# Bank assignment of four PSUM jobs, the path that produces the cross-query remainder, ScalarE order within a tick, and the wait before the first MLP transpose back

A Trainium2 kernel in raw Bass, reviewed for correctness before it was run.

## The reference

~~~python
import numpy as np
import jax
import jax.numpy as jnp
def _softmax(x, axis=-1):
    return jax.nn.softmax(x, axis=axis)
def _gelu(x):
    return jax.nn.gelu(x, approximate=True)
def _silu(x):
    return jax.nn.silu(x)
def _sigmoid(x):
    return jax.nn.sigmoid(x)
def _layernorm(x, axis=-1, eps=1e-05):
    m = jnp.mean(x, axis=axis, keepdims=True)
    v = jnp.var(x, axis=axis, keepdims=True)
    return (x - m) / jnp.sqrt(v + eps)
def _scatter_add(tgt, idx, src, axis=0):
    return tgt.at[idx].add(src)
def _segment_sum(src, seg, n):
    return jax.ops.segment_sum(src, seg, n)
kernel_name = 'mk_pixart_seq_d1_seqx_r8_355142'
def setup_inputs(seed: int=0):
    np.random.seed(seed)
    _w = jnp.asarray
    def _rec_inputs():
        import jax
        import jax.numpy as jnp
        _rk = jax.random.key(seed)
        x = -0.0002928 + 1 * jax.random.normal(jax.random.fold_in(_rk, 1), (32, 128, 128), jnp.float32)
        _lenS = 128 - jax.random.randint(jax.random.fold_in(_rk, 7), (32,), 0, max(1, 128 // 4) + 1, jnp.int32)
        _lenS2 = 77 - jax.random.randint(jax.random.fold_in(_rk, 8), (32,), 0, max(1, 77 // 4) + 1, jnp.int32)
        cond_1024 = 0.0061147 + 1.02565 * jax.random.normal(jax.random.fold_in(_rk, 11), (32, 128), jnp.float32)
        _ctx_1024P = jax.random.normal(jax.random.fold_in(_rk, 12), (32, 16, 128), jnp.float32)
        _ctx_1024c = jax.random.dirichlet(jax.random.fold_in(_rk, 512), 0.3 * jnp.ones((16,), jnp.float32), (32, 77))
        _ctx_1024t = jnp.einsum('bsk,bkd->bsd', _ctx_1024c, _ctx_1024P)
        _ctx_1024t = _ctx_1024t * jax.lax.rsqrt(jnp.mean(jnp.square(_ctx_1024t)) + 1e-12) * 0.953939
        ctx_1024 = -0.00265004 + 0.998804 * (_ctx_1024t + 0.3 * jax.random.normal(jax.random.fold_in(_rk, 612), (32, 77, 128), jnp.float32))
        return (x, cond_1024, ctx_1024)
    x, cond_1024, ctx_1024 = _rec_inputs()
    def _L0_xcond_setup():
        import jax, jax.numpy as jnp
        import numpy as np
        LN_EPS = 1e-06
        def _ln(x):
            mu = jnp.mean(x, axis=-1, keepdims=True)
            var = jnp.var(x, axis=-1, keepdims=True)
            return (x - mu) * jax.lax.rsqrt(var + LN_EPS)
        key = jax.random.key(seed)
        H, NH = (128, 16)
        B, N, S = (4, 128, 77)
        MLP = int(H * 4.0)
        ks = jax.random.split(key, 20)
        s = 1.0 / np.sqrt(H)
        return {'x': jax.random.normal(ks[0], (B, N, H), jnp.float32), 'c': jax.random.normal(ks[1], (B, H), jnp.float32), 'context': jax.random.normal(ks[2], (B, S, H), jnp.float32), 'W_mod': jax.random.normal(ks[3], (H, 6 * H), jnp.float32) * s, 'b_mod': jnp.zeros((6 * H,), jnp.float32), 'W_qkv': jax.random.normal(ks[4], (H, 3 * H), jnp.float32) * s, 'b_qkv': jnp.zeros((3 * H,), jnp.float32), 'W_proj': jax.random.normal(ks[5], (H, H), jnp.float32) * s, 'b_proj': jnp.zeros((H,), jnp.float32), 'W_qc': jax.random.normal(ks[6], (H, H), jnp.float32) * s, 'b_qc': jnp.zeros((H,), jnp.float32), 'W_kvc': jax.random.normal(ks[7], (H, 2 * H), jnp.float32) * s, 'b_kvc': jnp.zeros((2 * H,), jnp.float32), 'W_cproj': jax.random.normal(ks[8], (H, H), jnp.float32) * s, 'b_cproj': jnp.zeros((H,), jnp.float32), 'W_mlp1': jax.random.normal(ks[9], (H, MLP), jnp.float32) * s, 'b_mlp1': jnp.zeros((MLP,), jnp.float32), 'W_mlp2': jax.random.normal(ks[10], (MLP, H), jnp.float32) * (1.0 / np.sqrt(MLP)), 'b_mlp2': jnp.zeros((H,), jnp.float32)}
    _L0_xcond_all = _L0_xcond_setup()
    _L0_xcond_in = {k: v for k, v in _L0_xcond_all.items() if k in ('W_mod', 'b_mod', 'W_qkv', 'b_qkv', 'W_proj', 'b_proj', 'W_qc', 'b_qc', 'W_kvc', 'b_kvc', 'W_cproj', 'b_cproj', 'W_mlp1', 'b_mlp1', 'W_mlp2', 'b_mlp2')}
    del _L0_xcond_all
    return {'x': x, 'cond_1024': cond_1024, 'ctx_1024': ctx_1024, 'L0_xcond_W_mod': _L0_xcond_in['W_mod'], 'L0_xcond_b_mod': _L0_xcond_in['b_mod'], 'L0_xcond_W_qkv': _L0_xcond_in['W_qkv'], 'L0_xcond_b_qkv': _L0_xcond_in['b_qkv'], 'L0_xcond_W_proj': _L0_xcond_in['W_proj'], 'L0_xcond_b_proj': _L0_xcond_in['b_proj'], 'L0_xcond_W_qc': _L0_xcond_in['W_qc'], 'L0_xcond_b_qc': _L0_xcond_in['b_qc'], 'L0_xcond_W_kvc': _L0_xcond_in['W_kvc'], 'L0_xcond_b_kvc': _L0_xcond_in['b_kvc'], 'L0_xcond_W_cproj': _L0_xcond_in['W_cproj'], 'L0_xcond_b_cproj': _L0_xcond_in['b_cproj'], 'L0_xcond_W_mlp1': _L0_xcond_in['W_mlp1'], 'L0_xcond_b_mlp1': _L0_xcond_in['b_mlp1'], 'L0_xcond_W_mlp2': _L0_xcond_in['W_mlp2'], 'L0_xcond_b_mlp2': _L0_xcond_in['b_mlp2']}
def reference(x, cond_1024, ctx_1024, L0_xcond_W_mod, L0_xcond_b_mod, L0_xcond_W_qkv, L0_xcond_b_qkv, L0_xcond_W_proj, L0_xcond_b_proj, L0_xcond_W_qc, L0_xcond_b_qc, L0_xcond_W_kvc, L0_xcond_b_kvc, L0_xcond_W_cproj, L0_xcond_b_cproj, L0_xcond_W_mlp1, L0_xcond_b_mlp1, L0_xcond_W_mlp2, L0_xcond_b_mlp2):
    import jax
    import jax.numpy as jnp
    def _L0_xcond_ref(x, c, context, W_mod, b_mod, W_qkv, b_qkv, W_proj, b_proj, W_qc, b_qc, W_kvc, b_kvc, W_cproj, b_cproj, W_mlp1, b_mlp1, W_mlp2, b_mlp2):
        import jax, jax.numpy as jnp
        import numpy as np
        LN_EPS = 1e-06
        def _ln(x):
            mu = jnp.mean(x, axis=-1, keepdims=True)
            var = jnp.var(x, axis=-1, keepdims=True)
            return (x - mu) * jax.lax.rsqrt(var + LN_EPS)
        B, N, H = x.shape
        NH = 16
        hd = H // NH
        scale = hd ** (-0.5)
        c_proj = jax.nn.silu(c) @ W_mod + b_mod
        shift_a, scale_a, gate_a, shift_m, scale_m, gate_m = jnp.split(c_proj, 6, axis=-1)
        def modulate(t, shift, sc):
            return t * (1 + sc[:, None]) + shift[:, None]
        x_norm = modulate(_ln(x), shift_a, scale_a)
        qkv = x_norm @ W_qkv + b_qkv
        q, k, v = jnp.split(qkv, 3, axis=-1)
        q = q.reshape(B, N, NH, hd).transpose(0, 2, 1, 3)
        k = k.reshape(B, N, NH, hd).transpose(0, 2, 1, 3)
        v = v.reshape(B, N, NH, hd).transpose(0, 2, 1, 3)
        attn_w = jax.nn.softmax(jnp.einsum('bhqd,bhkd->bhqk', q, k) * scale, axis=-1)
        attn_out = jnp.einsum('bhqk,bhkd->bhqd', attn_w, v)
        attn_out = attn_out.transpose(0, 2, 1, 3).reshape(B, N, H)
        attn_out = attn_out @ W_proj + b_proj
        x = x + gate_a[:, None] * attn_out
        S = context.shape[1]
        q_c = _ln(x) @ W_qc + b_qc
        kv_c = _ln(context) @ W_kvc + b_kvc
        k_c, v_c = jnp.split(kv_c, 2, axis=-1)
        q_c = q_c.reshape(B, N, NH, hd).transpose(0, 2, 1, 3)
        k_c = k_c.reshape(B, S, NH, hd).transpose(0, 2, 1, 3)
        v_c = v_c.reshape(B, S, NH, hd).transpose(0, 2, 1, 3)
        c_attn_w = jax.nn.softmax(jnp.einsum('bhqd,bhsd->bhqs', q_c, k_c) * scale, axis=-1)
        c_attn_out = jnp.einsum('bhqs,bhsd->bhqd', c_attn_w, v_c)
        c_attn_out = c_attn_out.transpose(0, 2, 1, 3).reshape(B, N, H)
        c_attn_out = c_attn_out @ W_cproj + b_cproj
        x = x + c_attn_out
        x_norm2 = modulate(_ln(x), shift_m, scale_m)
        h = jax.nn.gelu(x_norm2 @ W_mlp1 + b_mlp1)
        h = h @ W_mlp2 + b_mlp2
        x = x + gate_m[:, None] * h
        return x
    x = _L0_xcond_ref(x, cond_1024, ctx_1024, L0_xcond_W_mod, L0_xcond_b_mod, L0_xcond_W_qkv, L0_xcond_b_qkv, L0_xcond_W_proj, L0_xcond_b_proj, L0_xcond_W_qc, L0_xcond_b_qc, L0_xcond_W_kvc, L0_xcond_b_kvc, L0_xcond_W_cproj, L0_xcond_b_cproj, L0_xcond_W_mlp1, L0_xcond_b_mlp1, L0_xcond_W_mlp2, L0_xcond_b_mlp2)
    return x
_drawn_inputs = setup_inputs
def setup_inputs(seed=0):
    import zlib
    import numpy as np
    out = dict(_drawn_inputs(seed))
    spreads = {'L0_xcond_b_mod': (0.0, 0.1),
     'L0_xcond_b_qkv': (0.0, 0.1),
     'L0_xcond_b_proj': (0.0, 0.1),
     'L0_xcond_b_qc': (0.0, 0.493),
     'L0_xcond_b_kvc': (0.0, 0.1),
     'L0_xcond_b_cproj': (0.0, 0.1),
     'L0_xcond_b_mlp1': (0.0, 0.1),
     'L0_xcond_b_mlp2': (0.0, 0.1)}
    factors = {}
    for name, (base, spread) in spreads.items():
        noise = np.random.default_rng([zlib.crc32(name.encode()), seed]).standard_normal(out[name].shape)
        drawn = base * np.exp(spread * noise) if base else spread * noise
        out[name] = jnp.asarray(drawn.astype(out[name].dtype))
    for name, factor in factors.items():
        out[name] = (out[name] * factor).astype(out[name].dtype)
    return out
~~~

## The kernel before

This version failed with a data race:

~~~text
PsumBankConflict: PSUM bank conflict (core 0): PE WRITE(ps7) and the earlier DVE READ(ps7) both use PSUM bank 7, partitions 0-31, and nothing orders them: the earlier instruction is DVE instruction #872 and engine PE is only synchronized with DVE instructions through #871. Two engines may not access one 2048-byte PSUM bank within the same 32-partition quadrant at the same time, reads included and whether or not their bytes overlap (here partitions 0-127 on DVE and 0-127 on PE): the bank is one single-ported RAM per partition and the hardware does not arbitrate. On trn2 the NEFF runs to completion and NRT reports TRAINIUM_NC_ERROR_TYPE_PSUM_COLLISION (NRT_EXEC_COMPLETED_WITH_ERR, code 1004), a colliding read can return corrupted data and a colliding Activation or DVE write is mostly dropped; measured for every pairing of a PE write, an Activation read or write and a DVE read or write in one block, clean across quadrants and across banks. Order the two with a semaphore wait, or put them on different banks. (neuron-cc's scheduler fences such pairs, in a pass concourse does not run; Tile serializes the accesses to each PSUM bank.)
Prior Instruction I-1875 : DVE TensorTensor wait:S[projc_ps]>=16 out=[dt.float32@xs_set+3840:[[4096, 128], [1, 256]]] in=[dt.float32@xs_set+3840:[[4096, 128], [1, 256]], dt.float32@ps7_set:[[512, 128], [1, 256]]] op=AluOpType.add  update:S[x2_set]++1
[cut]
~~~

Parts that the change does not touch are left out, as marked.

~~~python
from contextlib import ExitStack
import concourse.bass as bass
from concourse import mybir
B, T, C = 32, 128, 128
H, D = 16, 8
S = 77
F = 512
G = 2
NPAIR = B // G
GT, GS = G * T, G * S
NF = F // 128
MG = 4
NGRP = B // MG
NU = 8
TICKS = 2 * NU
EPS = 1e-6
SCALE = float(D) ** -0.5
COMBOS = [(0, 0), (0, 1), (0, 2), (1, 0), (1, 1), (2, 0)]
NCMB = len(COMBOS)
ZROW = D * NCMB
MROW = 126
def self_max(t):
    return ("here", t) if t < NU else None
def self_exp(t):
    return ("here", t - NU) if t >= NU else None
def self_pv(t):
    return ("here", t - NU - 1) if t > NU else ("back1", NU - 1) if t == 0 else None
def cross_max(t):
    return ("back2", t - NU) if t >= NU else None
def cross_exp(t):
    return ("back3", t) if t < NU else None
def cross_pv(t):
    return ("back3", t - 1) if 1 <= t <= NU else None
def ring(*streams):
    return [(n, *f(t)) for t in range(TICKS) for n, f in streams if f(t)]
MAX_RING = ring(("self", self_max), ("cross", cross_max))
EXP_RING = ring(("self", self_exp), ("cross", cross_exp))
MISC = [("max_c1", "back3", 0), ("o_t", "back1", 1), ("ctx_t", "back1", 0), ("x_t", "ahead", 0),
        ("ob_t", "back1", 1), ("max_s0", "here", 0), ("qk", "ahead", 1), ("proj", "back1", 0), ("v", "ahead", 1),
        ("y_t", "back1", 0), ("max_s1", "here", 1), ("oc_t", "back3", 1), ("kv_c", "back1", 0), ("obc_t", "back3", 1),
        ("max_c0", "back2", 1), ("x1_t", "back1", 0), ("proj_c", "back3", 1), ("q_c", "back1", 0)]
BANK = {name: bank for name, _, bank in MISC}
class Pair:
    def __init__(self, i, k):
        self.i, self.k = i, k
        self.n = 2 * i + k
        self.par = k % 2
        self.turn = i + k // 2
    def exists(self):
        return not isinstance(self.n, int) or 0 <= self.n < NPAIR
    def first(self, m=1):
        return isinstance(self.n, int) and self.n < m
    def shift(self, d):
        return Pair(self.i, self.k + d)
class Slot:
    def __init__(self, i, k):
        here = Pair(i, k)
        self.pairs = {"far": here.shift(2), "ahead": here.shift(1), "here": here,
                      "back1": here.shift(-1), "back2": here.shift(-2), "back3": here.shift(-3)}
        self.i, self.k = i, k
    def pair(self, whose):
        p = self.pairs[whose]
        return p if p.exists() else None
    def unit(self, use):
        return (self.pair(use[0]), use[1]) if use and self.pair(use[0]) else None
    def last(self, n=0):
# ... lines 67 to 69 left out
    def bank_before(self, uses, stream, u):
        at = next(n for n, (name, _, unit) in enumerate(uses) if (name, unit) == (stream, u))
        bank, slot = at % 2, self
        for _ in range(3 * len(uses)):
            at -= 2
            if at < 0:
                slot, at = slot.before(), at + len(uses)
            name, whose, unit = uses[at]
            if slot.pairs[whose].exists():
                return bank, (name, slot.pairs[whose], unit)
        return bank, None
    def job_before(self, name):
        names = [m[0] for m in MISC]
        slot, at = self, names.index(name)
        for _ in range(4 * len(MISC)):
# ... lines 85 to 87 left out
            job, whose, bank = MISC[at]
            if bank == BANK[name] and slot.pairs[whose].exists():
                return job, slot.pairs[whose]
        return None
FIRST_SLOT, LAST_SLOT = -2, NPAIR + 2
LOOP = (2, (NPAIR - 2) // 2)
# ... lines 94 to 101 left out
def block_kernel(nc, x, cond, ctx, w_mod, b_mod, w_qkv, b_qkv, w_proj, b_proj, w_qc, b_qc, w_kvc, b_kvc,
                 w_cproj, b_cproj, w_mlp1, b_mlp1, w_mlp2, b_mlp2, out):
    f32, bf16 = mybir.dt.float32, mybir.dt.bfloat16
    ALU, ACT, AX = mybir.AluOpType, mybir.ActivationFunctionType, mybir.AxisListType
    es = ExitStack()
    with es:
        def sb(name, shape, dt=f32):
            return es.enter_context(nc.sbuf_tensor(name, shape, dt))
# ... lines 110 to 112 left out
        def sem(name):
            sems[name] = es.enter_context(nc.semaphore(name))
# ... lines 115 to 127 left out
        bmod_sb = sb("bmod_sb", [C, 6])
        bdh = sb("bdh", [C, 4])
        bv_sb = sb("bv_sb", [C, 2])
        bo_sb = sb("bo_sb", [C, 3])
# ... lines 132 to 140 left out
        gb_m = sb("gb_m", [C, B])
        eps_sb = sb("eps_sb", [128, MG])
        mhalf = sb("mhalf", [128, MG])
        qk_st = pairbuf("qk_st", [128, H, 2, GT], bf16)
        qkc_st = pairbuf("qkc_st", [128, H, 2, GT], bf16)
        v_m = pairbuf("v_m", [T, G, H, 32])
        vc_m = pairbuf("vc_m", [T, G, H, 32])
        ln = {}
        for kind, rows in (("x", T), ("ctx", S), ("x1", T)):
            ln[kind] = dict(rows=rows, stats=sb(f"{kind}_stats", [rows, G, 6]), mv=sb(f"{kind}_mv", [rows, G, 2]),
                            ve=sb(f"{kind}_ve", [rows, G]), rstd=sb(f"{kind}_rstd", [rows, G]),
                            xn=sb(f"{kind}_n", [rows, G, C]))
        xmT = sb("xmT", [C, GT])
        cT = sb("cT", [C, GS])
        x1T = sb("x1T", [C, GT])
        qkp = sb("qkp", [C, 2, 3, GT], bf16)
        qkcp = sb("qkcp", [C, 2, 3, GT], bf16)
        qkr = sb("qkr", [C, 2, GT])
        kcx = sb("kcx", [C, GS])
        qcr = sb("qcr", [C, GT])
        kcr = sb("kcr", [C, GS])
        mx = sb("mx", [T, G, H])
        mxc = sb("mxc", [T, G, H])
        nm = sb("nm", [T, G, 2, H], bf16)
        nmc = sb("nmc", [T, G, 2, H], bf16)
        nmT = sb("nmT", [2 * H, G, T], bf16)
        nmcT = sb("nmcT", [2 * H, G, T], bf16)
        p_s = [sb(f"p_s{i}", [T, 4, T]) for i in range(2)]
        p_c = [sb(f"p_c{i}", [T, 4, T]) for i in range(2)]
        att = {}
        for kind in ("s", "c"):
            att[kind] = dict(sum=sb(f"{kind}_sum", [128, G, 2, T]),
                             rden=sb(f"{kind}_rden", [T, 2 * G, 8]),
                             o=sb(f"{kind}_o", [T, 2 * G, 8, D]))
        oT = sb("oT", [C, GT])
        ocT = sb("ocT", [C, GT])
        yT = sb("yT", [C, GT])
        bc3 = sb("bc3", [C, 3], bf16)
        bcr = sb("bcr", [C, 1])
# ... lines 180 to 191 left out
        ps = [es.enter_context(nc.psum_tensor(f"ps{i}", [128, 512], f32)) for i in range(8)]
        ps_max, ps_st, ps_o, ps_oc, ps_misc = ps[0:2], ps[2:4], ps[4], ps[5], ps[6:8]
        ps_nt, ps_h, ps_y, ps_yt = ps[4], ps[0:4], ps[5], ps[7]
        for name in ("w_in wm_in wq_in bm_in bd_in b_in x_in0 x_in1 x_in2 x_in3 c_in0 c_in1 c_in2 c_in3 z_pool z_dve zq_set zk_set zv_set zvc_set zs1_in zc0_in zc1_in "
                     "pad_set id_set wdh_set cond_t condT_set "
                     "tanh_set sig_set silu_set mod_ps mod_set bo_ps bo_set gb_set bc1_set bcr_set bc2_set bc3_set bc_ps bc_set "
                     "xt_ps qk_ps v_ps ctxt_ps kvc_ps proj_ps yt_ps x1t_ps qc_ps projc_ps mts_ps mtc_ps "
                     "smax_ps smaxc_ps st_ps stc_ps pv_ps pvc_ps ot_ps obt_ps oct_ps obct_ps "
                     "xmT_set qk0_set v_set cT_set kvc0_set y_set x1T_set qc0_set exp_set expc_set "
                     "sum_set sumc_set oT_set ocT_set "
                     "qkr_set kcr_set qcr_set mx_set mxc_set nmh_set nm_set nmch_set nmc_set nmT_set "
                     "nmcT_set rden_set o_set rdenc_set oc_set x1_set x2_set "
                     "qk1_set qk2_set kc1_set kc2_set qc1_set qc2_set "
                     "qk_in0 qk_in1 qkc_in0 qkc_in1 m_in0 m_in1 mc_in0 mc_in1 "
                     "m_stats_set m_mv_set m_ve_set m_rstd_set m_n_set m_nt_ps m_nT_set m_h_ps m_hT_set m_y_ps "
                     "m_y_set m_yt_ps m_out_set out0 out1").split():
            sem(name)
        for name in ("SP", "Pool", "DVE"):
            sem(f"held_{name}")
        for kind in ln:
            for what in ("stats", "mv", "ve", "rstd", "n"):
                sem(f"{kind}_{what}_set")
        def w(eng, name, value):
            eng.wait_ge(sems[name], value)
        def hold(eng, name, value):
            eng.wait_ge(sems[name], value)
            eng.sem_inc(sems[f"held_{eng.engine.name}"], 1)
        EMPTIED = {"proj": ("y_set", lambda p: p.n + 1), "max_c1": ("nmcT_set", lambda p: 2 * p.n + 2),
                   "y_t": ("x1_set", lambda p: p.n + 1), "ctx_t": ("cT_set", lambda p: p.n + 1),
                   "kv_c": ("kvc0_set", lambda p: p.n + 1), "x1_t": ("x1T_set", lambda p: p.n + 1),
                   "max_s0": ("nmT_set", lambda p: 2 * p.n + 1), "q_c": ("qcr_set", lambda p: p.n + 1),
                   "x_t": ("xmT_set", lambda p: p.n + 1), "qk": ("qkr_set", lambda p: p.n + 1),
                   "max_s1": ("nmT_set", lambda p: 2 * p.n + 2), "proj_c": ("x2_set", lambda p: p.n + 1),
                   "v": ("v_set", lambda p: p.n + 1),
                   "max_c0": ("nmcT_set", lambda p: 2 * p.n + 1), "o_t": ("o_set", lambda p: p.n + 1),
                   "ob_t": ("oT_set", lambda p: p.n + 1), "oc_t": ("oc_set", lambda p: p.n + 1),
                   "obc_t": ("ocT_set", lambda p: p.n + 1)}
        def batch(p, b):
            return bass.ds(2 * p.n + b, 1) if not isinstance(p.n, int) else slice(2 * p.n + b, 2 * p.n + b + 1)
        def batches(p):
            return bass.ds(2 * p.n, G) if not isinstance(p.n, int) else slice(2 * p.n, 2 * p.n + G)
        def column(tile, p, b):
            return tile[:, batch(p, b)]
        key_parts = [qkcp[:, 1, n].rearrange("c (b k) -> c b k", b=G)[:, :, 0:S] for n in range(3)]
        u32 = mybir.dt.uint32
        block = es.enter_context(nc.Block())
        @block.sync
        def _(sp):
            def o_rows(src):
# ... lines 241 to 250 left out
            for dst, src in ((wqkv_sb, w_qkv), (wqc_sb, w_qc), (wkvc_sb, w_kvc)):
                sp.dma_start(dst[:], src).then_inc(sems["wq_in"], 16)
            with nc.allow_non_contiguous_dma(reason="bias columns"):
                sp.dma_start(bmod_sb[:], b_mod.rearrange("(k c) -> c k", k=6)).then_inc(sems["bm_in"], 16)
                for n, (src, at) in enumerate(((b_qkv, 0), (b_qkv, C), (b_qc, 0), (b_kvc, 0))):
                    sp.dma_start(bdh[:, n:n + 1],
                                 src[at:at + C].rearrange("(h d o) -> d h o", d=D, o=1)).then_inc(sems["bd_in"], 16)
                for n, (src, at) in enumerate(((b_qkv, 2 * C), (b_kvc, C))):
# ... lines 259 to 277 left out
            def slot(s):
                a, h, f, e = (s.pair(n) for n in ("ahead", "here", "back2", "back3"))
                if e:
                    w(sp, "nmcT_set", 2 * e.n + 2)
# ... lines 282 to 332 left out
        def _(pool):
# ... lines 334 to 342 left out
            def rstd(kind, p):
                L = ln[kind]
# ... lines 345 to 348 left out
                if not p.first():
                    w(pool, f"{kind}_n_set", p.n)
                nc.gpsimd.tensor_tensor(L["rstd"][:], L["ve"][:], mhalf[0:L["rows"], 0:G],
                                        ALU.pow).then_inc(sems[f"{kind}_rstd_set"], 1)
            def parts(p, rest, dst, left, mid, last, loaded):
                if not p.first():
                    q = p.shift(-1)
                    w(pool, f"{loaded}{q.par}", 16 * NCMB * (q.turn + 1))
                hold(pool, left, p.n + 1)
                nc.gpsimd.tensor_copy(dst[1], rest).then_inc(sems[mid], 1)
                w(pool, mid, p.n + 1)
                nc.gpsimd.tensor_tensor(dst[2], rest, dst[1], ALU.subtract).then_inc(sems[last], 1)
            def leave(p, whole, first, rest, ready, name):
                w(pool, ready, p.n + 1)
                nc.gpsimd.tensor_tensor(rest, whole, first, ALU.subtract).then_inc(sems[name], 1)
            def slot(s):
                far, a, h, d, f = (s.pair(n) for n in ("far", "ahead", "here", "back1", "back2"))
                if f:
                    parts(f, qcr[:], [qkcp[:, 0, n] for n in range(3)], "qcr_set", "qc1_set", "qc2_set", "qkc_in")
                if a:
                    parts(a, qkr[:], [qkp[:, :, n] for n in range(3)], "qkr_set", "qk1_set", "qk2_set", "qk_in")
                if d:
                    rstd("x1", d)
                if h:
                    rstd("ctx", h)
                if d:
                    leave(d, kcx[:].rearrange("c (b k) -> c b k", b=G), key_parts[0],
                          kcr[:].rearrange("c (b k) -> c b k", b=G), "kvc0_set", "kcr_set")
                    parts(d, kcr[:].rearrange("c (b k) -> c b k", b=G), key_parts, "kcr_set", "kc1_set", "kc2_set", "qkc_in")
                if far:
                    rstd("x", far)
                    if far.first():
                        pool.wait_ge(sems["wq_in"], 16 * 3)
                        for n, (src, at) in enumerate(((wqkv_sb, 0), (wqkv_sb, C), (wqc_sb, 0), (wkvc_sb, 0))):
                            nc.gpsimd.tensor_copy(wdh[:, n].rearrange("c (d h) -> c d h", d=D),
                                                  src[:, at:at + C].rearrange("c (h d) -> c d h", d=D)).then_inc(sems["wdh_set"], 1)
                        nc.gpsimd.memset(qk_st[0][:, :, 1].bitcast(u32), 0).then_inc(sems["z_pool"], 1)
# ... lines 386 to 397 left out
        def _(dve):
# ... lines 399 to 429 left out
            def stats(kind, p, src):
                L = ln[kind]
# ... lines 432 to 434 left out
            def aggregate(kind, p):
                L = ln[kind]
# ... lines 437 to 440 left out
            def normalise(kind, p, src, taken):
                L = ln[kind]
# ... lines 443 to 474 left out
            def attention_out(p, kind, job, ready, rden_name, name, taken):
# ... lines 476 to 481 left out
                nc.vector.tensor_tensor(att[kind]["o"][:], src[:, :, :, 0:D],
                                        att[kind]["rden"][:].unsqueeze(3).to_broadcast([T, 2 * G, 8, D]),
                                        ALU.mult).then_inc(sems[name], 1)
            def rest(psum, bias, part, dst):
                return nc.vector.scalar_tensor_tensor(dst, psum, bias, part, ALU.add, ALU.subtract)
            def residual(p, ready, job, name):
# ... lines 488 to 529 left out
            def slot(s):
                far, a, h, d, f, e = (s.pair(n) for n in ("far", "ahead", "here", "back1", "back2", "back3"))
                for t in range(TICKS):
                    if t == 6 and s.last(1):
                        dve.wait_ge(sems["x2_set"], NPAIR - 2)
                        m_norm(0, 0, True)
                    if t == 0 and s.last():
# ... lines 537 to 539 left out
                    if t == 10 and e:
                        attention_out(e, "c", "oc_t", "oct_ps", "rdenc_set", "oc_set", "obct_ps")
                    if t == 12 and d:
                        normalise("x1", d, x_of(d), "x1t_ps")
                    use = s.unit(self_max(t))
                    if use:
                        maxima(*use, s, "self", "smax_ps", mx, T, "mx_set")
                    use = s.unit(cross_max(t))
                    if use:
                        maxima(*use, s, "cross", "smaxc_ps", mxc, S, "mxc_set")
                    if t == 3 and h:
                        minus_max(h, 0, mx, nm, "mx_set", "nmh_set", "nm_set", "mts_ps")
# ... lines 552 to 563 left out
                    if t == 6 and a:
                        w(dve, "qk0_set", a.n + 1)
                        if not a.first():
                            w(dve, "qk2_set", a.n)
                        rest(ps_misc[BANK["qk"]][:, 0:GT], bdh[:, 0:1], qkp[:, 0, 0], qkr[:, 0])
                        rest(ps_misc[BANK["qk"]][:, GT:2 * GT], bdh[:, 1:2], qkp[:, 1, 0],
                             qkr[:, 1]).then_inc(sems["qkr_set"], 1)
                    if t == 9 and d:
                        hold(dve, "x1_set", d.n + 1)
                        stats("x1", d, x_of(d))
                        aggregate("x1", d)
                    if t == 10 and h:
                        arrived("c_in", h, 2 * LOOP[0] - 1)
                        stats("ctx", h, ctx_of(h))
                        aggregate("ctx", h)
                    if t == 14:
                        if e:
                            residual(e, "projc_ps", "proj_c", "x2_set")
                        if far:
                            arrived("x_in", far, 2 * LOOP[0])
                            stats("x", far, x_of(far))
                            aggregate("x", far)
                            if far.first():
                                around(v_m, T, 1, "zv_set")
                    if t == 15:
                        if d:
                            w(dve, "qc0_set", d.n + 1)
                            if not d.first():
                                w(dve, "qc2_set", d.n)
                            rest(ps_misc[BANK["q_c"]][:, 0:GT], bdh[:, 2:3], qkcp[:, 0, 0], qcr[:]).then_inc(sems["qcr_set"], 1)
                        if h:
                            normalise("ctx", h, ctx_of(h), "ctxt_ps")
                if a and a.first():
                    bias_tables()
                    nc.vector.memset(qkcp[:].bitcast(u32), 0).then_inc(sems["pad_set"], 1)
                    around(vc_m, S, 2, "zvc_set")
            slots(dve, slot)
            dve.wait_ge(sems["x2_set"], NPAIR)
            m_norm(2, 0)
            m_residual(0, 0, True)
            m_norm(3, 1)
            m_residual(1, 1, True)
            with dve.Fori(1, NGRP // 2 - 1) as i:
                m_norm(2 * i + 2, 0)
                m_residual(2 * i, 0)
                m_norm(2 * i + 3, 1)
                m_residual(2 * i + 1, 1)
            m_residual(NGRP - 2, 0)
            m_residual(NGRP - 1, 1)
        @block.scalar
        def _(act):
            act.wait_ge(sems["condT_set"], 1)
            nc.scalar.activation(tanh_c[:], condT[:], ACT.Tanh, scale=0.5).then_inc(sems["tanh_set"], 1)
            def exps(p, u, s, stream, ready, dst, name, pv):
                bank, _ = s.bank_before(EXP_RING, stream, u)
                w(act, ready, NU * p.n + u + 1)
# ... lines 620 to 623 left out
            def values(dst, keys, src):
                for s_ in range(2):
                    for b in range(G):
                        last = nc.scalar.activation(
                            dst[0:keys, b].rearrange("t (m s) n -> t m s n", s=2)[:, :, s_, 2 * D * s_:2 * D * s_ + D],
                            src[:, b * C:(b + 1) * C].rearrange("t (m s d) -> t m s d", s=2, d=D)[:, :, s_, :], ACT.Copy)
                return last
            def empty_max(p, b, job, ready, dst, name, loaded):
                w(act, ready, 2 * p.n + b + 1)
                if not p.first():
                    q = p.shift(-1)
                    w(act, f"{loaded}{q.par}", 16 * G * (q.turn + 1))
                nc.scalar.activation(dst[:, b], ps_misc[BANK[job]][:].bitcast(bf16)[0:2 * H, 0:T],
                                     ACT.Copy).then_inc(sems[name], 1)
            def sums(p, kind, src, ready, name, taken):
                w(act, ready, NU * p.n + NU)
                if not p.first():
                    w(act, taken, p.n)
                nc.scalar.activation(att[kind]["sum"][:].rearrange("c b r q -> c (b r q)"), src[:, :],
                                     ACT.Copy).then_inc(sems[name], 1)
            def copy(dst, src, ready, p, name, taken):
                w(act, ready, p.n + 1)
                if not p.first():
                    w(act, taken, p.n)
                nc.scalar.activation(dst, src, ACT.Copy).then_inc(sems[name], 1)
            def one(tile, g, b):
                return tile[:, bass.ds(MG * g + b, 1) if not isinstance(g, int) else slice(MG * g + b, MG * g + b + 1)]
            def m_modulate(g, par, first=False):
# ... lines 652 to 655 left out
                last.then_inc(sems["m_nT_set"], 1)
            def m_gelu(g, par, chunks=range(NF)):
                for k in chunks:
                    w(act, "m_h_ps", NF * g + k + 1)
                    nc.scalar.activation(hT[par][:, k], ps_h[k][:, :], ACT.Gelu_apprx_tanh,
                                         bias=b1_sb[:, k:k + 1]).then_inc(sems["m_hT_set"], 1)
            def m_gate(g, par, first=False):
                w(act, "m_y_ps", g + 1)
# ... lines 664 to 667 left out
            def slot(s):
                a, h, d, f, e = (s.pair(n) for n in ("ahead", "here", "back1", "back2", "back3"))
                for t in range(TICKS):
# ... lines 671 to 676 left out
                    if t == 5 and h:
                        empty_max(h, 0, "max_s0", "mts_ps", nmT, "nmT_set", "m_in")
                    if t == 9 and h:
                        empty_max(h, 1, "max_s1", "mts_ps", nmT, "nmT_set", "m_in")
                    if t == 13 and f:
                        empty_max(f, 0, "max_c0", "mtc_ps", nmcT, "nmcT_set", "mc_in")
                    if t == 1 and d:
                        sums(d, "s", ps_o, "pv_ps", "sum_set", "ot_ps")
                    if t == 3 and d:
                        copy(cT[:], ps_misc[BANK["ctx_t"]][:, 0:GS], "ctxt_ps", d, "cT_set", "kvc_ps")
                    if t == 4 and a:
                        w(act, "xt_ps", a.n + 1)
# ... lines 689 to 692 left out
                        for b in range(G):
                            last = nc.scalar.activation(xmT[:, b * T:(b + 1) * T],
                                                        ps_misc[BANK["x_t"]][:, b * T:(b + 1) * T], ACT.Identity,
                                                        bias=column(mod[:, 0], a, b), scale=column(mod[:, 1], a, b))
                        last.then_inc(sems["xmT_set"], 1)
                    if t == 5 and d:
                        copy(oT[:], ps_misc[BANK["ob_t"]][:, 0:GT], "obt_ps", d, "oT_set", "proj_ps")
                    if t == 6 and a:
                        w(act, "qk_ps", a.n + 1)
                        src = ps_misc[BANK["qk"]]
                        if a.first():
                            act.wait_ge(sems["bd_in"], 16 * 4)
                        else:
                            q = a.shift(-1)
                            w(act, f"qk_in{q.par}", 16 * NCMB * (q.turn + 1))
                        nc.scalar.activation(qkp[:, 0, 0], src[:, 0:GT], ACT.Identity, bias=bdh[:, 0:1])
                        nc.scalar.activation(qkp[:, 1, 0], src[:, GT:2 * GT], ACT.Identity,
                                             bias=bdh[:, 1:2]).then_inc(sems["qk0_set"], 1)
                    if t == 7 and d:
                        w(act, "proj_ps", d.n + 1)
                        if not d.first():
                            w(act, "yt_ps", d.n)
                        for b in range(G):
                            last = nc.scalar.activation(yT[:, b * T:(b + 1) * T],
                                                        ps_misc[BANK["proj"]][:, b * T:(b + 1) * T], ACT.Identity,
                                                        bias=column(gb_a, d, b), scale=column(mod[:, 2], d, b))
                        last.then_inc(sems["y_set"], 1)
                    if t == 8 and a:
                        w(act, "v_ps", a.n + 1)
                        if a.first():
                            act.wait_ge(sems["zv_set"], 1)
                        if not a.first(2):
                            w(act, "pv_ps", NU * (a.n - 1))
                        values(v_m[a.par], T, ps_misc[BANK["v"]][:, 0:G * C]).then_inc(sems["v_set"], 1)
                    if t == 9 and e:
                        sums(e, "c", ps_oc, "pvc_ps", "sumc_set", "oct_ps")
                    if t == 10 and s.last():
                        m_gelu(0, 0, range(0, 2))
                    if t == 12 and e:
                        copy(ocT[:], ps_misc[BANK["obc_t"]][:, 0:GT], "obct_ps", e, "ocT_set", "projc_ps")
                    if t == 14 and d:
                        w(act, "x1t_ps", d.n + 1)
                        nc.scalar.activation(x1T[:], ps_misc[BANK["x1_t"]][:, 0:GT], ACT.Copy).then_inc(sems["x1T_set"], 1)
                    use = s.unit(self_exp(t))
                    if use:
                        exps(*use, s, "self", "st_ps", p_s, "exp_set", "pv_ps")
                    use = s.unit(cross_exp(t))
                    if use:
                        exps(*use, s, "cross", "stc_ps", p_c, "expc_set", "pvc_ps")
                    if t == 15 and d:
                        w(act, "qc_ps", d.n + 1)
                        if not d.first():
                            q = d.shift(-1)
                            w(act, f"qkc_in{q.par}", 16 * NCMB * (q.turn + 1))
                        nc.scalar.activation(qkcp[:, 0, 0], ps_misc[BANK["q_c"]][:, 0:GT], ACT.Identity,
                                             bias=bdh[:, 2:3]).then_inc(sems["qc0_set"], 1)
                    if t == 11 and d:
                        w(act, "kvc_ps", d.n + 1)
                        src = ps_misc[BANK["kv_c"]]
                        if d.first():
                            act.wait_ge(sems["pad_set"], 1)
                            act.wait_ge(sems["zvc_set"], 1)
                        else:
                            q = d.shift(-1)
                            w(act, f"qkc_in{q.par}", 16 * NCMB * (q.turn + 1))
                            w(act, "kcr_set", d.n)
                        nc.scalar.activation(key_parts[0], src[:, 0:GS].rearrange("c (b k) -> c b k", b=G), ACT.Identity,
                                             bias=bdh[:, 3:4])
                        nc.scalar.activation(kcx[:], src[:, 0:GS], ACT.Identity, bias=bdh[:, 3:4])
                        if not d.first(2):
                            w(act, "pvc_ps", NU * (d.n - 1))
                        values(vc_m[d.par], S, src[0:S, GS:GS + G * C]).then_inc(sems["kvc0_set"], 1)
                if s.last():
                    m_gelu(0, 0, range(2, NF))
            slots(act, slot)
            m_gate(0, 0)
            m_gelu(1, 1)
            m_modulate(2, 0)
            m_gate(1, 1)
            with act.Fori(1, NGRP // 2 - 1) as i:
                for k in range(2):
                    m_gelu(2 * i + k, k)
                    m_modulate(2 * i + k + 1, (k + 1) % 2)
                    m_gate(2 * i + k, k)
            m_gelu(NGRP - 2, 0)
            m_modulate(NGRP - 1, 1)
            m_gate(NGRP - 2, 0)
            m_gelu(NGRP - 1, 1)
            m_gate(NGRP - 1, 1)
        @block.tensor
        def _(pe):
# ... lines 784 to 791 left out
            def bank(s, name):
                before = s.job_before(name)
                if before:
                    job, p = before
                    name_, count = EMPTIED[job]
                    w(pe, name_, count(p))
                return ps_misc[BANK[name]]
            def scores(p, u, dst, st, keys, counted):
                b, c = divmod(u, 4)
# ... lines 801 to 820 left out
            def ring_bank(s, uses, tiles, stream, u, names):
                n, before = s.bank_before(uses, stream, u)
                if before:
                    name, q, unit = before
                    w(pe, names[name], NU * q.n + unit + 1)
                return tiles[n]
# ... lines 827 to 854 left out
            def slot(s):
# ... lines 856 to 875 left out
                def flip_y(job, src, p, ready, counted):
                    flip(job, p, [src[:, b * T:(b + 1) * T] for b in range(G)], ready, counted)
                def project(job, p, weights, src, ready, counted, cols=GT):
                    dst = bank(s, job)
                    w(pe, ready, p.n + 1)
# ... lines 881 to 886 left out
                for t in range(TICKS):
# ... lines 888 to 931 left out
                    if s.last(1) and t == 7:
                        pe.wait_ge(sems["sum_set"], NPAIR)
                        m_transpose(0, 0, True)
                    if s.last():
                        if t in (1, 3):
                            pe.wait_ge(sems["mxc_set"], NU * NPAIR)
                            m_up(0, 0, True, (t // 2,))
                        if t == 5:
                            m_transpose(1, 1)
                        if t in (8, 10):
                            pe.wait_ge(sems["expc_set"], NU * NPAIR)
                            m_up(0, 0, True, (t // 2 - 2,))
                        if t == 12:
# ... lines 945 to 953 left out
                    if t == 4:
                        if d:
                            flip_out("ob_t", "s", d, "o_set", "obt_ps")
                        if h:
                            max_t("max_s0", h, 0, nm, "nm_set", "mts_ps")
                    if t == 5 and a:
                        dst = bank(s, "qk")
                        if a.first():
                            pe.wait_ge(sems["wdh_set"], 4)
                        w(pe, "xmT_set", a.n + 1)
                        mm(dst[:, 0:GT], wdh[:, 0], xmT[:], start=True, stop=True)
                        mm(dst[:, GT:2 * GT], wdh[:, 1], xmT[:], start=True, stop=True).then_inc(sems["qk_ps"], 1)
                    if t == 6 and d:
                        project("proj", d, wproj_sb[:], oT[:], "oT_set", "proj_ps")
# ... lines 968 to 988 left out
                    if t == 11 and e:
                        flip_out("obc_t", "c", e, "oc_set", "obct_ps")
                    if t == 12 and f:
                        max_t("max_c0", f, 0, nmc, "nmc_set", "mtc_ps")
                    if t == 13 and d:
                        transposed("x1_t", "x1", d, T, "x1t_ps")
                    if t == 13 and e:
                        dst = bank(s, "proj_c")
                        w(pe, "ocT_set", e.n + 1)
                        mm(dst[:, 0:G * C], ones3[:], bc_rows[:].unsqueeze(1).to_broadcast([3, G, C]), start=True, stop=False)
                        for b in range(G):
                            last = mm(dst[:, b * C:(b + 1) * C], ocT[:, b * T:(b + 1) * T], wcproj_sb[:], start=False,
                                      stop=(b == G - 1))
                        last.then_inc(sems["projc_ps"], 1)
                    if t == 14 and d:
                        project("q_c", d, wdh[:, 2], x1T[:], "x1T_set", "qc_ps")
                if a and a.first():
                    pe.wait_ge(sems["w_in"], 16 * 6)
                    pe.wait_ge(sems["b_in"], 16 * 8)
                    mm(ps_max[1][:, 0:1], wproj_sb[:], bv_sb[:, 0:1], start=True, stop=True)
                    mm(ps_max[1][:, 1:2], wcproj_sb[:], bv_sb[:, 1:2], start=True, stop=True).then_inc(sems["bo_ps"], 1)
                    pe.wait_ge(sems["bc3_set"], 1)
                    tr(ps_max[1][:].bitcast(bf16)[0:3, 0:C], bc3[:], ident16[:]).then_inc(sems["bc_ps"], 1)
                    pe.wait_ge(sems["bc_set"], 1)
            slots(pe, slot)
            pe.wait_ge(sems["sumc_set"], NPAIR)
            m_down(0, 0, True)
            m_up(1, 1, chunks=range(2, NF))
            m_back(0, 0, True)
            m_transpose(2, 0)
            m_down(1, 1)
            with pe.Fori(1, NGRP // 2 - 1) as i:
                for k in range(2):
                    m_up(2 * i + k, k)
                    m_back(2 * i + k - 1, (k + 1) % 2)
                    m_transpose(2 * i + k + 1, (k + 1) % 2)
                    m_down(2 * i + k, k)
            m_up(NGRP - 2, 0)
            m_back(NGRP - 3, 1)
            m_transpose(NGRP - 1, 1)
            m_down(NGRP - 2, 0)
            m_up(NGRP - 1, 1)
            m_back(NGRP - 2, 0)
            m_down(NGRP - 1, 1)
            m_back(NGRP - 1, 1)
_INS = ["x", "cond_1024", "ctx_1024"] + ["L0_xcond_" + n for n in (
    "W_mod", "b_mod", "W_qkv", "b_qkv", "W_proj", "b_proj", "W_qc", "b_qc", "W_kvc", "b_kvc", "W_cproj", "b_cproj",
    "W_mlp1", "b_mlp1", "W_mlp2", "b_mlp2")]
def kernel(**inputs):
# ... lines 1038 to 1042 left out
    for name in _INS:
        a = np.ascontiguousarray(inputs[name])
        arrays[name] = a
        args.append(nc.dram_tensor(name, a.shape, mybir.dt.from_np(a.dtype), kind="ExternalInput").ap())
    args.append(nc.dram_tensor("out", (B, T, C), mybir.dt.float32, kind="ExternalOutput").ap())
# ... lines 1048 to 1051 left out
~~~

## The change

The change keeps the last cross-projection residual from meeting the MLP tail in one PSUM bank. `proj_c` and `max_c0` go to bank 0, `x1_t` and `q_c` to bank 1, and TensorE waits for every `x2_set` before its first `m_back`. The cross-query remainder leaves VectorE: ScalarE drains `q_c` twice, once to bf16 and once to a new fp32 buffer `qcx`, and GpSimd subtracts the two, as the keys already do with `kcx`. The PSUM bank is therefore free as soon as ScalarE has read it, and ScalarE drains `kv_c` and `q_c` ahead of that tick's exponentials.

~~~diff
--- before.py
+++ after.py
@@ -37,9 +37,9 @@
 EXP_RING = ring(("self", self_exp), ("cross", cross_exp))
 MISC = [("max_c1", "back3", 0), ("o_t", "back1", 1), ("ctx_t", "back1", 0), ("x_t", "ahead", 0),
         ("ob_t", "back1", 1), ("max_s0", "here", 0), ("qk", "ahead", 1), ("proj", "back1", 0), ("v", "ahead", 1),
         ("y_t", "back1", 0), ("max_s1", "here", 1), ("oc_t", "back3", 1), ("kv_c", "back1", 0), ("obc_t", "back3", 1),
-        ("max_c0", "back2", 1), ("x1_t", "back1", 0), ("proj_c", "back3", 1), ("q_c", "back1", 0)]
+        ("max_c0", "back2", 0), ("x1_t", "back1", 1), ("proj_c", "back3", 0), ("q_c", "back1", 1)]
 BANK = {name: bank for name, _, bank in MISC}
 class Pair:
     def __init__(self, i, k):
         self.i, self.k = i, k
@@ -155,8 +155,9 @@
         x1T = sb("x1T", [C, GT])
         qkp = sb("qkp", [C, 2, 3, GT], bf16)
         qkcp = sb("qkcp", [C, 2, 3, GT], bf16)
         qkr = sb("qkr", [C, 2, GT])
+        qcx = sb("qcx", [C, GT])
         kcx = sb("kcx", [C, GS])
         qcr = sb("qcr", [C, GT])
         kcr = sb("kcr", [C, GS])
         mx = sb("mx", [T, G, H])
@@ -218,9 +219,9 @@
             eng.sem_inc(sems[f"held_{eng.engine.name}"], 1)
         EMPTIED = {"proj": ("y_set", lambda p: p.n + 1), "max_c1": ("nmcT_set", lambda p: 2 * p.n + 2),
                    "y_t": ("x1_set", lambda p: p.n + 1), "ctx_t": ("cT_set", lambda p: p.n + 1),
                    "kv_c": ("kvc0_set", lambda p: p.n + 1), "x1_t": ("x1T_set", lambda p: p.n + 1),
-                   "max_s0": ("nmT_set", lambda p: 2 * p.n + 1), "q_c": ("qcr_set", lambda p: p.n + 1),
+                   "max_s0": ("nmT_set", lambda p: 2 * p.n + 1), "q_c": ("qc0_set", lambda p: p.n + 1),
                    "x_t": ("xmT_set", lambda p: p.n + 1), "qk": ("qkr_set", lambda p: p.n + 1),
                    "max_s1": ("nmT_set", lambda p: 2 * p.n + 2), "proj_c": ("x2_set", lambda p: p.n + 1),
                    "v": ("v_set", lambda p: p.n + 1),
                    "max_c0": ("nmcT_set", lambda p: 2 * p.n + 1), "o_t": ("o_set", lambda p: p.n + 1),
@@ -363,8 +364,9 @@
                 nc.gpsimd.tensor_tensor(rest, whole, first, ALU.subtract).then_inc(sems[name], 1)
             def slot(s):
                 far, a, h, d, f = (s.pair(n) for n in ("far", "ahead", "here", "back1", "back2"))
                 if f:
+                    leave(f, qcx[:], qkcp[:, 0, 0], qcr[:], "qc0_set", "qcr_set")
                     parts(f, qcr[:], [qkcp[:, 0, n] for n in range(3)], "qcr_set", "qc1_set", "qc2_set", "qkc_in")
                 if a:
                     parts(a, qkr[:], [qkp[:, :, n] for n in range(3)], "qkr_set", "qk1_set", "qk2_set", "qk_in")
                 if d:
@@ -585,13 +587,8 @@
                             aggregate("x", far)
                             if far.first():
                                 around(v_m, T, 1, "zv_set")
                     if t == 15:
-                        if d:
-                            w(dve, "qc0_set", d.n + 1)
-                            if not d.first():
-                                w(dve, "qc2_set", d.n)
-                            rest(ps_misc[BANK["q_c"]][:, 0:GT], bdh[:, 2:3], qkcp[:, 0, 0], qcr[:]).then_inc(sems["qcr_set"], 1)
                         if h:
                             normalise("ctx", h, ctx_of(h), "ctxt_ps")
                 if a and a.first():
                     bias_tables()
@@ -725,28 +722,8 @@
                             w(act, "pv_ps", NU * (a.n - 1))
                         values(v_m[a.par], T, ps_misc[BANK["v"]][:, 0:G * C]).then_inc(sems["v_set"], 1)
                     if t == 9 and e:
                         sums(e, "c", ps_oc, "pvc_ps", "sumc_set", "oct_ps")
-                    if t == 10 and s.last():
-                        m_gelu(0, 0, range(0, 2))
-                    if t == 12 and e:
-                        copy(ocT[:], ps_misc[BANK["obc_t"]][:, 0:GT], "obct_ps", e, "ocT_set", "projc_ps")
-                    if t == 14 and d:
-                        w(act, "x1t_ps", d.n + 1)
-                        nc.scalar.activation(x1T[:], ps_misc[BANK["x1_t"]][:, 0:GT], ACT.Copy).then_inc(sems["x1T_set"], 1)
-                    use = s.unit(self_exp(t))
-                    if use:
-                        exps(*use, s, "self", "st_ps", p_s, "exp_set", "pv_ps")
-                    use = s.unit(cross_exp(t))
-                    if use:
-                        exps(*use, s, "cross", "stc_ps", p_c, "expc_set", "pvc_ps")
-                    if t == 15 and d:
-                        w(act, "qc_ps", d.n + 1)
-                        if not d.first():
-                            q = d.shift(-1)
-                            w(act, f"qkc_in{q.par}", 16 * NCMB * (q.turn + 1))
-                        nc.scalar.activation(qkcp[:, 0, 0], ps_misc[BANK["q_c"]][:, 0:GT], ACT.Identity,
-                                             bias=bdh[:, 2:3]).then_inc(sems["qc0_set"], 1)
                     if t == 11 and d:
                         w(act, "kvc_ps", d.n + 1)
                         src = ps_misc[BANK["kv_c"]]
                         if d.first():
@@ -761,8 +738,30 @@
                         nc.scalar.activation(kcx[:], src[:, 0:GS], ACT.Identity, bias=bdh[:, 3:4])
                         if not d.first(2):
                             w(act, "pvc_ps", NU * (d.n - 1))
                         values(vc_m[d.par], S, src[0:S, GS:GS + G * C]).then_inc(sems["kvc0_set"], 1)
+                    if t == 10 and s.last():
+                        m_gelu(0, 0, range(0, 2))
+                    if t == 12 and e:
+                        copy(ocT[:], ps_misc[BANK["obc_t"]][:, 0:GT], "obct_ps", e, "ocT_set", "projc_ps")
+                    if t == 14 and d:
+                        w(act, "x1t_ps", d.n + 1)
+                        nc.scalar.activation(x1T[:], ps_misc[BANK["x1_t"]][:, 0:GT], ACT.Copy).then_inc(sems["x1T_set"], 1)
+                    if t == 15 and d:
+                        w(act, "qc_ps", d.n + 1)
+                        if not d.first():
+                            q = d.shift(-1)
+                            w(act, f"qkc_in{q.par}", 16 * NCMB * (q.turn + 1))
+                            w(act, "qcr_set", d.n)
+                        nc.scalar.activation(qkcp[:, 0, 0], ps_misc[BANK["q_c"]][:, 0:GT], ACT.Identity, bias=bdh[:, 2:3])
+                        nc.scalar.activation(qcx[:], ps_misc[BANK["q_c"]][:, 0:GT], ACT.Identity,
+                                             bias=bdh[:, 2:3]).then_inc(sems["qc0_set"], 1)
+                    use = s.unit(self_exp(t))
+                    if use:
+                        exps(*use, s, "self", "st_ps", p_s, "exp_set", "pv_ps")
+                    use = s.unit(cross_exp(t))
+                    if use:
+                        exps(*use, s, "cross", "stc_ps", p_c, "expc_set", "pvc_ps")
                 if s.last():
                     m_gelu(0, 0, range(2, NF))
             slots(act, slot)
             m_gate(0, 0)
@@ -1013,8 +1012,9 @@
             slots(pe, slot)
             pe.wait_ge(sems["sumc_set"], NPAIR)
             m_down(0, 0, True)
             m_up(1, 1, chunks=range(2, NF))
+            pe.wait_ge(sems["x2_set"], NPAIR)
             m_back(0, 0, True)
             m_transpose(2, 0)
             m_down(1, 1)
             with pe.Fori(1, NGRP // 2 - 1) as i:
~~~

## The check

The check is the build for the chip, then a run in the instruction-level simulator with its race detector on. The run must end, and the outputs must be finite and agree with the reference within bounds. The ways it can end:

A. it passes
B. a data race: two accesses to the same memory (SBUF, PSUM or DRAM) that nothing orders, a PSUM bank conflict among them
C. a semaphore race: a wait that different increments can meet, or an increment or clear that is not ordered with a wait and can change what the wait sees
D. deadlock or hang: instructions wait on each other for ever, whether the build finds the cycle, the simulator stops, or the run times out
E. NaN or inf turns up in an output or on the way
F. wrong values: finite, but they differ from the reference by more than the check allows
G. a read of memory that was never written or still holds another tile's data, or an access out of bounds
H. the build refuses the kernel: no space, an operand or instruction that the hardware rules do not allow, or a check of the builder such as low-precision accumulation
I. the chip stops the program with an error

## The review, before the run

**Reported conflict.** The tail uses `ps_nt, ps_h, ps_y, ps_yt = ps[4], ps[0:4], ps[5], ps[7]`, so ps6 has no tail user. `proj_c` now sits in ps6. The last ps7 readers are `oc_t` (VectorE) and `obc_t` (ScalarE) of pair 15. TensorE takes `oc_set` before `obc_t` and `ocT_set` before `proj_c`. The added `pe.wait_ge(sems["x2_set"], NPAIR)` also covers the last residual. The Trainium skill's PSUM page makes any two engines on one bank and quadrant a collision, so each hand-over needs an edge.

**Bank 0 order.** The sequence is max_c1, ctx_t, x_t, max_s0, proj, y_t, kv_c, max_c0, proj_c.
- `max_c0` (tick 12) waits `kvc0_set`, which ScalarE raises at tick 11.
- `proj_c` (tick 13) waits `nmcT_set >= 2f+1`, raised at ScalarE tick 13.
- The next slot's `max_c1` waits `x2_set`, raised at VectorE tick 14. Its old wait was on the tick-15 remainder, so the new one is no later.

**Bank 1 order.** The sequence is o_t, ob_t, qk, v, max_s1, oc_t, obc_t, x1_t, q_c.
- `x1_t` waits `ocT_set` (ScalarE tick 12).
- `q_c` waits `x1T_set`, which it needs anyway.
- The next `o_t` waits `qc0_set`. That increment sits on the second of two in-order ScalarE reads, so it covers both.

**Edge slots.**
- Slot 1: `x1_t` falls back to `max_s1` of pair 1, `nmT_set >= 4`.
- Slot 17: `max_c0` of pair 15 falls back to `max_c1` of pair 14, `nmcT_set >= 30`. `oc_t` of pair 14 waits `qc0_set >= 16`.
- Slot 18: `proj_c` waits `nmcT_set >= 32`.
- All are reached by earlier work.

**qcx.** ScalarE writes it for pair n after `w(act, "qcr_set", d.n)`, so `leave` of pair n-1 has finished reading. GpSimd reads it after `qc0_set >= n+1`. Pair n is `back1` when written and `back2` one slot later when read. Pair 15 is handled in slot 17, inside the range.

**qkcp[:, 0, 0].** Readers are `leave` (covered by `qcr_set`) and the DMAs (covered by `qkc_in`). The pad memset was awaited at tick 11 of the first pair.

**qcr.** GpSimd is now writer and reader. `hold(pool, left, ...)` puts a wait between `leave` and `parts`. Its reuse is ordered through qc2_set, DMA, `qkc_in`, ScalarE and `qc0_set`.

**Waits removed from VectorE.** `qc0_set` and `qc2_set` protected only `qcr`, `qkcp` and the `q_c` bank, and VectorE no longer touches them for the cross query. Its visible remaining accesses have their own waits.

**Deadlock.** Moving `kv_c` and `q_c` ahead of the exponentials is safe if TensorE's producer does not need that tick's exponential. `q_c` is issued at tick 14 and read at 15. Tick-14 `pv` needs the exponential of tick 13, and a two-bank score ring needs at most tick 14. `kv_c` appears to follow the same one-tick lag. `qkc_in` for `back2` must already have arrived for `cross_max` from tick 8. GpSimd's `leave` opens its slot and needs only the previous slot's ScalarE tick 15. The `x2_set` wait in the tail needs only the slot-18 `projc_ps`.

**Numerics and shapes.** (psum + bias) minus its bf16 part is the same quantity as before. The operands are [128, 256], and `kcx` already uses this dtype mix. `proj_c` still begins with `start=True`. `qcx` costs 1 KiB per partition; a rough total stays under the usable SBUF.

**Least trust.** The MLP tail after the first `m_back` deserves the least: its helper bodies are not shown, and the earlier run stopped there. The hidden TensorE tick for `kv_c` comes next.

Chances: A 0.79, B 0.08, C 0.02, D 0.05, E 0.01, F 0.02, G 0.01, H 0.02, I 0.00.

Forecast: A.

## The result

The version passed the check.

## Why

**The reported conflict.** `B, T, C = 32, 128, 128` and `G = 2` give `NPAIR` = 16. The earlier report names a VectorE add with `wait:S[projc_ps]>=16` and `update:S[x2_set]++1`, so it is the residual of pair 15, reading `proj_c` from ps7. The TensorE side is cut.

In the old list, `proj_c` was the last ps7 job of a slot. Inside the pipeline the next `o_t` waited for `x2_set`, because `bank()` derives its waits from `MISC`. The tail writes through `ps_yt = ps[7]`, which is not in that list, so no wait was derived for it. This fits the report, where TensorE is one VectorE instruction behind.

Two edits now close it:
- `("proj_c", "back3", 0)` puts the residual's source in ps6. The printed tail names are `ps[4]`, `ps[0:4]`, `ps[5]` and `ps[7]`, so none uses ps6.
- `pe.wait_ge(sems["x2_set"], NPAIR)` orders the residual before `m_back(0, 0, True)`.

By reading, either edit alone removes that pair. Neither was run alone.

**What ps7 holds last now.** These are `oc_t` and `obc_t` of pair 15, in slot 18. `obc_t` waits for `oc_set`, and `proj_c` waits for `ocT_set`. TensorE has therefore seen both drains before the first `m_back`.

**The other moved jobs.** `job_before` is correct only if each bank's list order is the issue order. The printed TensorE ticks agree: `obc_t` 11, `max_c0` 12, `x1_t` then `proj_c` 13, `q_c` 14. `proj_c` waits for the `nmcT_set` that ScalarE raises at tick 13, and `x1_t` for the `ocT_set` of tick 12. Neither needs a later TensorE instruction. A list order different from the issue order would have produced waits on the wrong drain.

**Release of `q_c`.** ScalarE now reads the bank twice, and `qc0_set` is raised by the second read. `EMPTIED` names `qc0_set`. Had the increment stayed on the first activation, the bank's release would not have covered the second read, and GpSimd's `leave`, whose one wait is on `qc0_set`, could have read `qcx` before it was written.

**`qcx` and `qkcp[:, 0, 0]`.** ScalarE writes pair n in slot n+1 after `w(act, "qcr_set", d.n)`, so the subtraction of pair n-1 is done. That subtraction opens GpSimd's slot n+1, and its one wait is for ScalarE's tick 15 of slot n, so the printed waits close no cycle here. Without the wait, one longer way would still give the order, through `qc2_set`, the DMAs and `qkc_in`. The DMA lines are left out, and that variant was not run.

**`qcr`.** GpSimd now writes and reads it. `hold(pool, left, p.n + 1)` stands between the two.

**ScalarE order.** The blocks test different ticks, so the move matters only at ticks 11 and 15, where the `kv_c` and `q_c` drains now precede that tick's `exps`. The pv of unit u comes one tick after its exponential, so through pv `q_c`, issued at tick 14, needs at most the exponential of tick 13. The TensorE lines that place the scores are left out; the review allows the two-bank score ring tick 14, which also precedes the tick-15 drain.

**Numbers.** (psum + bias) minus its bf16 part is still what reaches `qcr`. The keys already used this path through `kcx`.

**What stays open.** The pass covers the lines left out, but it does not show which tail edit was needed, how near the outputs lie to the bounds, or whether the reorder saves time.

## On a chip

The Trainium skill's PSUM page says that a bank collision ends with status 1004 and possibly wrong data. The detector found none, but nothing shown ran on a chip. Timing there and the accuracy of ScalarE's table functions there remain open.

## The review in hindsight

The forecast was right. The deciding step was to list each bank's jobs in the new order, with the semaphore each next job waits for, and then to ask which banks the tail touches: "so ps6 has no tail user". The fallbacks in slots 1, 17 and 18 were counted with real values, and these are places where `job_before` skips pairs that do not exist and reaches further back for its wait.

One argument could have been firmer. For the `q_c` drain's wait on `qkc_in`, the review argued that it "must already have arrived for `cross_max` from tick 8". ScalarE's own tick-11 block already waits for the same `qkc_in` value in the same slot, so the tick-15 wait adds nothing new. This does not change the conclusion.

The doubts placed on the tail helpers and on the `kv_c` tick concerned lines left out above. The pass answers them for this build.

## What to carry to other kernels

Where waits are derived from a list of jobs, check what uses the same PSUM banks outside that list, above all the code after the pipelined loop. For each bank, find the last reader and the line by which the next writer's engine has seen it finish. When a drain moves to another engine or becomes two reads, check that the bank's release covers every read; here both reads are on ScalarE, in order, and the second one raises the semaphore.
